# A change to a kernel

A Trainium2 kernel in Tile. Each change is traced through the code before it is run; then its result is given, and at the end why.

## The inputs

The reference program's inputs, by name, type and shape:

~~~text
x: float32 [8, 128, 64, 64]
L0_conv_off_w: float32 [27, 128, 3, 3]
L0_conv_off_b: float32 [27]
L0_conv_w: float32 [128, 128, 3, 3]
L0_conv_b: float32 [128]
L0_conv_gamma: float32 [128]
L0_conv_beta: float32 [128]
L1_conv_gate_w: float32 [4, 128]
L1_conv_gate_b: float32 [4]
L1_conv_gate_bias: float32 [4]
L1_conv_expert_w: float32 [4, 128, 128, 3, 3]
L1_conv_expert_b: float32 [4, 128]
L1_conv_shared_w: float32 [128, 128, 3, 3]
L1_conv_shared_b: float32 [128]
~~~

## The kernel

This version passes the check below. Parts that the changes do not touch are left out, as marked.

~~~python
from contextlib import ExitStack
import concourse.bass as bass
import concourse.tile as tile
from concourse import mybir
from concourse._compat import with_exitstack
from concourse.masks import make_identity
F32 = mybir.dt.float32
I32 = mybir.dt.int32
AF = mybir.ActivationFunctionType
ALU = mybir.AluOpType
AX = mybir.AxisListType
PSUM = bass.MemoryType.PSUM
DRAM = bass.MemoryType.DRAM
P = 128
H = W = 64
HW = H * W
HP = WP = H + 2
TAPS = 9
NT = HW // P
CH = 512
NCH = HW // CH
TPC = CH // P
TH = NT // 2
NQ = HP * WP // P
TQ = 4
MARGIN = WP + 1
NE = 4
TOPK = 2
GN_EPS = 1e-5
BN_EPS = 1e-5
REACH = 2
NR = 2 * REACH + 1
T = 4
Q = T + 2 * REACH
HALF = Q * Q
NCOL = 15
NROW = H // T
NB = NROW // 2
GT = 3
NGR = NCOL // GT
M = 3 * T
WB = W + 2
ROWPAD = REACH
NQI = H + 2 * ROWPAD
XSTEP = TAPS * T
YSTEP = TAPS * W
GROW = NR * YSTEP
EARLY = 2
BLOCK = "block"
OFF_AT = 16
XROW = (NCOL + 1) * T * XSTEP
JROW = Q * XROW
PLANE = 3 * WB
ROW = 3 * PLANE
# ... lines 55 to 73 left out
):
    nc = tc.nc
    B = x.shape[0]
    const = ctx.enter_context(tc.tile_pool(name="const", bufs=1))
    small = ctx.enter_context(tc.tile_pool(name="small", bufs=2))
    dram = ctx.enter_context(tc.tile_pool(name="dram", bufs=1, space=DRAM))
    gsel = const.tile([P, 32, 4], F32, name="gsel")
# ... lines 81 to 90 left out
    nhalf = const.tile([P, 1], F32, name="nhalf")
    nc.gpsimd.memset(nhalf, -0.5)
    db_sb = const.tile([P, 1], F32, name="db_sb")
    gamma_sb = const.tile([P, 1], F32, name="gamma_sb")
    beta_sb = const.tile([P, 1], F32, name="beta_sb")
    ydram = [dram.tile([P, HW], F32, name=f"yd{b}") for b in range(B)]
    ymv = const.tile([P, 2], F32, name="ymv")
    def rsqrt(dst, var, eps):
        ve = small.tile([P, 1], F32, name="ve")
        nc.vector.tensor_scalar(ve, var, eps, None, ALU.add)
        nc.gpsimd.tensor_tensor(dst, ve, nhalf, ALU.pow)
    def group_affine(ps_s, stats, scale=None, shift=None):
        mv = small.tile([P, 2], F32, name="mv")
        nc.vector.bn_aggr(mv, stats)
        pm = ps_s.tile([P, 4], F32, name="pm", tag="pss")
        nc.tensor.matmul(pm[:, 0:1], lhsT=gsel, rhs=mv[:, 0:1], start=True, stop=True)
        d = small.tile([P, 1], F32, name="d")
        nc.vector.tensor_tensor(d, mv[:, 0:1], pm[:, 0:1], ALU.subtract)
        e = small.tile([P, 1], F32, name="e")
        nc.vector.scalar_tensor_tensor(e, d, d, mv[:, 1:2], ALU.mult, ALU.add)
        pv = ps_s.tile([P, 4], F32, name="pv", tag="pss")
        nc.tensor.matmul(pv[:, 0:1], lhsT=gsel, rhs=e, start=True, stop=True)
        gm = small.tile([P, 1], F32, name="gm")
        nc.vector.tensor_tensor(gm, mv[:, 0:1], d, ALU.subtract)
        if scale is None:
            scale = small.tile([P, 1], F32, name="scale")
            shift = small.tile([P, 1], F32, name="shift")
        rsqrt(scale, pv[:, 0:1], GN_EPS)
        nc.vector.scalar_tensor_tensor(shift, gm, -1.0, scale, ALU.mult, ALU.mult)
        pooled = small.tile([P, 1], F32, name="pooled")
        nc.vector.tensor_tensor(pooled, d, scale, ALU.mult)
        return scale, shift, pooled
    def clear_border(t):
        nc.gpsimd.memset(t[:, 0, :], 0.0)
        nc.gpsimd.memset(t[:, HP - 1, :], 0.0)
        nc.gpsimd.memset(t[:, 1 : HP - 1, 0:1], 0.0)
        nc.gpsimd.memset(t[:, 1 : HP - 1, WP - 1 : WP], 0.0)
    def padded(pool, name):
        t = pool.tile([P, HP, WP], F32, name=name)
        clear_border(t)
        return t
    rowwise = [dram.tile([H, 27, W], F32, name=f"rowwise{b}") for b in range(B)]
    colwise = [dram.tile([TAPS, W, H], F32, name=f"colwise{b}") for b in range(B)]
    tables_y, tables_x = (
        [dram.tile([n], F32, name=f"tab{a}{i}") for i in range(2)]
# ... lines 136 to 138 left out
    steps = const.tile([P, NR], F32, name="steps")
    for r in range(NR):
        nc.gpsimd.memset(steps[:, r : r + 1], float(REACH - r))
    ones_r = const.tile([P, 1], F32, name="ones_r")
# ... lines 143 to 145 left out
    most = const.tile([P, B], F32, name="most")
    pads = [const.tile([P, NQI, W], F32, name=f"pad{i}") for i in range(2)]
    count_i = const.tile([1, 1], I32, name="count_i")
    def dense():
        with ExitStack() as st:
            st.enter_context(tc.manual_schedule())
            a1 = st.enter_context(tc.tile_pool(name="d1", bufs=1))
            a2 = st.enter_context(tc.tile_pool(name="d2", bufs=2))
            a3 = st.enter_context(tc.tile_pool(name="d3", bufs=2))
            a6 = st.enter_context(tc.tile_pool(name="d6", bufs=4))
            ps_c = st.enter_context(tc.tile_pool(name="ps_c", bufs=1, space=PSUM))
            ps_q = st.enter_context(tc.tile_pool(name="ps_q", bufs=3, space=PSUM))
            ps_y = st.enter_context(tc.tile_pool(name="ps_y", bufs=1, space=PSUM))
            picked = [a1.tile([P, NCOL, 2, Q, Q], F32, name=f"picked{i}") for i in range(2)]
# ... lines 160 to 162 left out
            offw_sb = a1.tile([P, TAPS, 32], F32, name="offw_sb")
            nc.gpsimd.memset(offw_sb[:, :, 27:32], 0.0)
            offu_sb = [a1.tile([P, 3, 32], F32, name=f"offu_sb{i}") for i in range(2)]
            offb_sb = a1.tile([P, 1], F32, name="offb_sb")
            nc.gpsimd.memset(offb_sb, 0.0)
            ident = a1.tile([P, P], F32, name="ident")
# ... lines 169 to 173 left out
            nudge = a1.tile([P, 2], F32, name="nudge")
# ... lines 175 to 183 left out
            combos = [a1.tile([P, H // 2, W], F32, name=f"combo{i}") for i in range(2)]
# ... lines 185 to 193 left out
            x_wts = [a1.tile([P, XROW], F32, name=f"xwts{i}") for i in range(3)]
            y_wts = [a1.tile([P, T, 3, W, 3], F32, name=f"ywts{i}") for i in range(2)]
            for t in y_wts:
                nc.gpsimd.memset(t, 0.0)
            samples = [a1.tile([P, 31, 3, WB], F32, name=f"samples{i}") for i in range(2)]
            dw_sb = a1.tile([P, TAPS, P], F32, name="dw_sb")
            ystats = a1.tile([P, B, NB + 1, 6], F32, name="ystats")
            ymvs = a1.tile([P, B, 2], F32, name="ymvs")
            count_f = a1.tile([1, 1], F32, name="count_f")
            nc.scalar.activation(count_f, nhalf[0:1], AF.Sigmoid)
            xts, ss, late = {}, {}, []
            bands = [(b, j) for b in range(B) for j in range(NB)]
            def pause(n):
                for _ in range(n):
                    yield
            def load_image(b):
                if b >= B:
                    return
                for q in range(4):
                    rows = slice(16 * q, 16 * q + 16)
                    nc.sync.dma_start(
                        out=pads[b % 2][:, ROWPAD + 16 * q : ROWPAD + 16 * q + 16],
                        in_=x[b].rearrange("c (h w) -> c h w", w=W)[:, rows],
                    )
                    yield from pause(4)
            def tables(b):
                if b == B:
                    return
                pad = pads[b % 2]
                yield from pause(12)
                stats = small.tile([P, NCH, 6], F32, name="stats")
                part = [
# ... lines 226 to 228 left out
                for c in range(NCH):
                    nc.vector.bn_stats(stats[:, c, :], part[c])
                    yield from pause(2)
                mv = small.tile([P, 2], F32, name="mv")
                nc.vector.bn_aggr(mv, stats)
                yield BLOCK
                pm = ps_c.tile([P, CH], F32, name="pm", tag="pc")
                nc.tensor.matmul(pm[:, 0:1], lhsT=gsel, rhs=mv[:, 0:1], start=True, stop=True)
                yield from pause(2)
                d = small.tile([P, 1], F32, name="d")
                nc.vector.tensor_tensor(d, mv[:, 0:1], pm[:, 0:1], ALU.subtract)
                ev = small.tile([P, 1], F32, name="e")
                nc.vector.scalar_tensor_tensor(ev, d, d, mv[:, 1:2], ALU.mult, ALU.add)
                gm = small.tile([P, 1], F32, name="gm")
                nc.vector.tensor_tensor(gm, mv[:, 0:1], d, ALU.subtract)
                yield BLOCK
                pv = ps_c.tile([P, CH], F32, name="pv", tag="pc")
                nc.tensor.matmul(pv[:, 0:1], lhsT=gsel, rhs=ev, start=True, stop=True)
                yield from pause(2)
                ve = small.tile([P, 1], F32, name="ve")
                nc.vector.tensor_scalar(ve, pv[:, 0:1], GN_EPS, None, ALU.add)
                yield from pause(3)
                scale = small.tile([P, 1], F32, name="scale")
                nc.gpsimd.tensor_tensor(scale, ve, nhalf, ALU.pow)
                yield from pause(8)
                shift = small.tile([P, 1], F32, name="shift")
                nc.vector.scalar_tensor_tensor(shift, gm, -1.0, scale, ALU.mult, ALU.mult)
                yield
                for c in range(0, NCH, 2):
# ... lines 258 to 260 left out
                    )
                    yield from pause(2)
                yield from pause(2)
                om = a1.tile([P, 2, HW // 4], F32, name="om", tag="om")
                omr = om[:, 0]
# ... lines 266 to 268 left out
                def combine(j):
# ... lines 270 to 273 left out
                    for half in range(2):
# ... lines 275 to 281 left out
                        )
                        yield from pause(2)
                combo_of = {1: combos[0], 2: combos[1], 0: combos[0], 3: combos[1]}
                weight_of = {
# ... lines 286 to 288 left out
                def tap(j, kx):
                    if kx == 1:
                        pcs[j] = ps_c.tile([P, CH], F32, name="pc", tag="pc")
                    lo, hi = max(0, 1 - kx), min(W, W + 1 - kx)
                    for q in range(4):
                        nc.tensor.matmul(
# ... lines 295 to 299 left out
                            start=(kx == 1), stop=(kx == 2),
                            skip_group_check=True,
                        )
                def taken(j):
                    return pcs.pop(j).rearrange("p (t w) -> p t w", w=W)
                def block(j):
                    yield BLOCK
                    for kx in (1, 0, 2):
                        tap(j, kx)
                    yield from pause(2)
                for j in (1, 2):
                    yield from combine(j)
# ... lines 312 to 323 left out
                yield
                by_rows = omr.rearrange("p (h w) -> p h w", w=W)
                turned = omc.rearrange("p w h -> p h w")
                if b:
                    nc.scalar.copy(turned, by_rows)
                else:
                    nc.scalar.copy(turned[:, 0 : H // 8], by_rows[:, 0 : H // 8])
                    nc.vector.tensor_copy(turned[:, H // 8 :], by_rows[:, H // 8 :])
                yield from pause(4)
                for j in range(4):
                    (nc.sync if b or j % 2 == 0 else nc.scalar).dma_start(
                        out=rowwise[b][H // 4 * j : H // 4 * (j + 1)].rearrange("h s w -> s h w"),
                        in_=omr[32 * j : 32 * j + 27].rearrange("p (h w) -> p h w", w=W),
                    )
                    (nc.gpsimd if b or j % 2 == 0 else nc.sync).dma_start(
                        out=colwise[b][:, :, H // 4 * j : H // 4 * (j + 1)],
                        in_=omc[32 * j + 9 : 32 * j + 18],
                    )
                nc.vector.tensor_reduce(
                    most[:, b : b + 1], omr, AX.X, ALU.max, apply_absolute_value=True
                )
                if b == 0:
                    for g in range(2):
                        pick(g)
                yield from pause(14)
                by_row = rowwise[b].rearrange("h (t k u) w -> h t k (u w)", t=3, k=3)
                for k in range(3):
                    lo, hi = max(0, k - 1), min(H, H + k - 1)
                    places = [(slice(lo, hi), slice(lo + 1 - k, hi + 1 - k), k)]
                    if k == 2:
                        places.append((slice(0, 1), slice(0, 1), 0))
                    if k == 0:
                        places.append((slice(H - 1, H), slice(H - 1, H), 2))
                    for outs, parts, v in places:
                        nc.sync.dma_start(out=raw_off[parts, v], in_=by_row[outs, 0::2, k])
                        parts = slice(W + parts.start, W + parts.stop)
                        (nc.gpsimd if b or k == 1 else nc.scalar).dma_start(
                            out=raw_off[parts, v, 0].rearrange("p (u h) -> p u h", u=3),
                            in_=colwise[b][k::3].rearrange("s w h -> w s h")[outs],
                        )
                if b == 0:
                    for _ in pixels(0):
                        pass
                yield from pause(30)
                def moved(side, t, *dims):
                    one = raw_off[sides[side], 0, t, 0:1]
                    step = {"v": [6 * W, 3], "j": [1, W], "u": [W + 1, 3]}
                    return bass.AP(
                        tensor=one.tensor, offset=one.offset - 1,
                        ap=[list(one.ap[0])] + [step[d] for d in dims],
                    )
                by_y, by_mask = (
                    t.rearrange("p (v j u) -> p v j u", v=3, u=3) for t in (dist[sides[0]], mask)
                )
                by_x = dist[sides[1]].rearrange("p (j u v) -> p j u v", v=3, u=3)
                for i in range(2):
                    nc.vector.tensor_scalar(
                        raw_off[:, 2 * i, 0], raw_off[:, 2 * i, 0], nudge[:, i : i + 1],
                        None, ALU.add,
                    )
                nc.vector.tensor_copy(by_y, moved(0, 0, "v", "j", "u"))
                nc.vector.tensor_copy(by_y[:, :, 0, 0], raw_off[sides[0], :, 0, 2 * W])
                nc.vector.tensor_copy(by_y[:, :, W - 1, 2], raw_off[sides[0], :, 0, W - 1])
                yield from pause(2)
                nc.vector.tensor_copy(by_x, moved(1, 0, "j", "u", "v"))
                nc.vector.tensor_copy(by_x[:, 0, 0], raw_off[sides[1], :, 0, 2 * W])
                nc.vector.tensor_copy(by_x[:, W - 1, 2], raw_off[sides[1], :, 0, W - 1])
                yield from pause(2)
                def tent(one, d, i, parts):
                    nc.scalar.activation(one, d, AF.Abs, bias=steps[parts, i : i + 1])
                    yield
                    nc.scalar.activation(one, one, AF.Relu, bias=1.0, scale=-1.0)
# ... lines 396 to 408 left out
                ):
                    nc.scalar.activation(out_, in_, AF.Sigmoid)
                yield from pause(2)
                work = a1.tile([P, NR, YSTEP], F32, name="work", tag="om")
                def store_y(i, n):
                    nc.sync.dma_start(
                        out=bass.AP(
                            tensor=y_table[b].tensor,
                            offset=y_table[b].offset + i * GROW + (NR - 1 - i) * YSTEP,
                            ap=[[GROW, H], [GROW - YSTEP, n], [1, YSTEP]],
                        ),
                        in_=work[sides[0], i : i + n],
                    )
                def edges(i):
                    for first, slot, left in ((0, NCOL * T, 0), (W - 2, NCOL * T + 2, W - Q)):
                        for c in range(2):
                            q = first + c + i - REACH - left
                            if 0 <= q < Q:
                                yield first + c, q, slot + c
                def to_table(engine, first, step, part):
                    engine.dma_start(
                        out=bass.AP(
                            tensor=x_table[b].tensor,
                            offset=x_table[b].offset + first,
                            ap=[[step, part.shape[0]], [JROW, part.shape[1]], [1, XSTEP]],
                        ),
                        in_=part,
                    )
                def store_x(i, j0, engines):
                    by_rows = work[W:P, i, j0 * XSTEP :].rearrange("p (j k) -> p j k", k=XSTEP)
                    parts = [
                        (slice(2 + c, W - 2, T), c + i, c, T * XSTEP) for c in range(T)
                    ]
                    pairs = {}
                    for w, q, slot in edges(i):
                        pairs.setdefault(w // T, []).append((w, q, slot))
                    for at in pairs.values():
                        w, q, slot = at[0]
                        parts.append((slice(w, w + len(at)), q, slot, XROW + XSTEP))
                    for k, (rows, q, slot, step) in enumerate(parts):
                        to_table(
                            engines[k % len(engines)],
                            j0 * JROW + q * XROW + slot * XSTEP, step, by_rows[rows],
                        )
                def store_early(j0, engines):
                    def block(rows, tents, j):
                        return early_x[rows, tents, j * XSTEP : (j + 1) * XSTEP]
                    k = 0
                    for j in range(j0, j0 + 2):
                        at = x_table[b].offset + j * JROW
                        for c in range(T):
                            engines[k % len(engines)].dma_start(
                                out=bass.AP(
                                    tensor=x_table[b].tensor,
                                    offset=at + c * XROW + c * XSTEP,
                                    ap=[[T * XSTEP, NCOL], [XROW, NR], [1, XSTEP]],
                                ),
                                in_=block(slice(2 + c, W - 2, T), slice(0, NR), j),
                            )
                            k += 1
                        for w in (0, 1, W - 2, W - 1):
                            mine = [
                                (i, q, slot) for i in range(NR) for v, q, slot in edges(i)
                                if v == w
                            ]
                            i, q, slot = mine[0]
                            engines[k % len(engines)].dma_start(
                                out=bass.AP(
                                    tensor=x_table[b].tensor,
                                    offset=at + q * XROW + slot * XSTEP,
                                    ap=[[0, 1], [XROW, len(mine)], [1, XSTEP]],
                                ),
                                in_=block(slice(w, w + 1), slice(i, i + len(mine)), j),
                            )
                            k += 1
                def masked(i):
                    nc.vector.tensor_tensor(work[0:W, i], work[0:W, i], mask, ALU.mult)
                if b:
                    for i in range(NR):
                        yield from tent(work[:, i], dist, i, slice(0, P))
                        yield from pause(5)
                        masked(i)
                        store_x(i, 0, (nc.sync,))
                        yield from pause(4)
                    store_y(0, NR)
                    return
                store_early(0, (nc.gpsimd, nc.gpsimd, nc.sync))
                load_x(0, nc.gpsimd, ((0, 8 * T), (NCOL * T, 4), (8 * T, 7 * T)))
                for i in range(NR):
                    for _ in tent(work[:, i], dist, i, slice(0, P)):
                        pass
                    masked(i)
                    store_y(i, 1)
                for k in range(2 * T):
                    load_y(0, k, nc.scalar if k % 2 else nc.sync)
                store_early(2, (nc.gpsimd,))
                load_x(1, nc.gpsimd)
                for k in range(2 * T):
                    load_y(1, k, nc.gpsimd)
                for i in range(NR):
                    store_x(i, 2 * EARLY, (nc.sync,))
            def load_y(g, k, engine):
                if g >= len(bands):
                    return
                b, j = bands[g]
                h, r = divmod(k, T)
                at = HALF * h + r * Q
                engine.dma_start(
                    out=y_wts[g % 2][at : at + NR * Q, r].rearrange("p a b c -> p (a b c)"),
                    in_=bass.AP(
                        tensor=y_table[b].tensor,
                        offset=y_table[b].offset + (2 * T * j + k) * GROW + (NR - 1) * YSTEP,
                        ap=[[GROW - YSTEP, NR], [0, Q], [1, YSTEP]],
                    ),
                )
# ... lines 524 to 539 left out
            def pick(g):
                b, j = bands[g]
                for h in range(2):
                    one = pads[b % 2][:, 2 * T * j + T * h : 2 * T * j + T * h + 1, 0:1]
                    nc.vector.tensor_copy(
                        picked[g % 2][:, :, h],
                        bass.AP(
                            tensor=one.tensor, offset=one.offset,
                            ap=[list(one.ap[0]), [T, NCOL], [W, Q], [1, Q]],
                        ),
                    )
            def pixels(g):
                xts[g] = a2.tile([P, NCOL, P], F32, name="xt")
                for c0 in range(0, NCOL, 4):
                    n = min(4, NCOL - c0)
                    pt = ps_c.tile([P, 4, P], F32, name="pt", tag="pc")
                    for c in range(n):
                        nc.tensor.transpose(
                            pt[:, c],
                            picked[g % 2][:, c0 + c].rearrange("p h y x -> p (h y x)"),
                            ident,
                        )
                    nc.scalar.copy(xts[g][:, c0 : c0 + n], pt[:, 0:n])
                    yield
            def width(q):
                return GT * T + 2 * (q in (0, NGR - 1))
            def weights(n):
                if n >= len(bands) * NGR:
                    return
                g, q = divmod(n, NGR)
                s = a6.tile([P, M, 3 * (GT * T + 2)], F32, name="s")
                by_x = x_wts[g % 3].rearrange("p (c m x) -> p m c x", m=M, x=3)
                by_y = y_wts[g % 2].rearrange("p r y w x -> p (r y) w x")
                main = GT * T * q
                parts = [(2 * (q == 0), main, 2 + main, GT * T)]
                if q == 0:
                    parts.append((0, NCOL * T, 0, 2))
                if q == NGR - 1:
                    parts.append((GT * T, NCOL * T + 2, W - 2, 2))
                for at, c, w, k in parts:
                    nc.vector.tensor_tensor(
                        s[:, :, 3 * at : 3 * (at + k)].rearrange("p m (c x) -> p m c x", x=3),
                        by_x[:, :, c : c + k], by_y[:, :, w : w + k], ALU.mult,
                    )
                ss[n] = s
            def sample(n):
                g, q = divmod(n, NGR)
                s, wide = ss.pop(n), 3 * width(q)
                pq = ps_q.tile([P, 2, CH], F32, name="pq")
                by_m = pq[:, :, 0 : M * wide].rearrange("p h (m k) -> p h m k", m=M)
                at = 0
                for c in range(GT * q, GT * q + GT):
                    k = 3 * (T + 2 * (c in (0, NCOL - 1)))
                    for h in range(2):
                        rows = slice(HALF * h, HALF * h + HALF)
                        nc.tensor.matmul(
                            by_m[:, h, :, at : at + k],
                            lhsT=xts[g][rows, c],
                            rhs=s[rows, :, at : at + k],
                            start=True, stop=True,
                        )
                    at += k
                t = samples[g % 2]
                one = t[:, 6:7, 0, 0:1]
                first = 0 if q == 0 else 2 + GT * T * q
                nc.scalar.copy(
                    bass.AP(
                        tensor=one.tensor, offset=one.offset + first,
                        ap=[
                            list(one.ap[0]), [M * PLANE, 2], [PLANE, M], [WB + 1, 3],
                            [1, width(q)],
                        ],
                    ),
                    by_m.rearrange("p h m (a x) -> p h m x a", x=3),
                )
                by_h = t[:, 6:30].rearrange("p (h m) x w -> p h m x w", h=2)
                if q == 0:
                    nc.vector.tensor_copy(by_h[:, :, :, 2, 1], by_m[..., 0])
                if q == NGR - 1:
                    nc.vector.tensor_copy(by_h[:, :, :, 0, W], by_m[..., wide - 1])
            def close(g):
                j = bands[g][1]
                t = samples[g % 2]
                inner = slice(1, W + 1)
                if j == 0:
                    nc.vector.tensor_copy(t[:, 5, :, inner], t[:, 6, :, inner])
                if j == NB - 1:
                    nc.vector.tensor_copy(t[:, 30, :, inner], t[:, 29, :, inner])
                else:
                    nc.vector.tensor_copy(
                        samples[(g + 1) % 2][:, 2:6, :, inner], t[:, 26:30, :, inner]
                    )
            def conv(g):
                b, j = bands[g]
                o = 2 * T * j - 1
                spans = (
                    [(0, 7)] if j == 0 else [(o, 8)] if j < NB - 1 else [(o, 5), (o + 5, 4)]
                )
                for e, (o, n) in enumerate(spans):
                    py = ps_y.tile([P, CH], F32, name="py")[:, 0 : n * W]
                    for i in range(TAPS):
                        yy, xx = divmod(i, 3)
                        m = 3 * (o + 1 - yy - 2 * T * j + 2) + yy
                        nc.tensor.matmul(
                            py,
                            lhsT=dw_sb[:, 3 * (2 - yy) + 2 - xx],
                            rhs=samples[g % 2][:, m : m + 3 * n - 2 : 3, xx, 1 : W + 1],
                            start=(i == 0), stop=(i == TAPS - 1),
                        )
                        yield
                    y = a3.tile([P, CH], F32, name="y")[:, 0 : n * W]
                    nc.scalar.activation(y, py, AF.Identity, bias=db_sb)
                    late.append((nc.vector.bn_stats, ystats[:, b, j + e, :], y))
                    nc.sync.dma_start(out=ydram[b][:, o * W : (o + n) * W], in_=y)
            STATS = 30
            made, later = tables(0), tables(1)
            for _ in load_image(0):
                pass
            raw = combos[0].rearrange("p h w -> p (h w)")
            raw_w = raw[:, 0 : TAPS * 27].rearrange("p (k s t) -> p k s t", s=3, t=TAPS)
            raw_b = raw[0:1, TAPS * 27 : TAPS * 27 + 27].rearrange("p (s t) -> p s t", t=TAPS)
            nc.sync.dma_start(out=raw_w.rearrange("p k s t -> p k (s t)"), in_=off_w)
            nc.sync.dma_start(out=raw_b.rearrange("p s t -> p (s t)"), in_=off_b)
            reversed_w = offw_sb[:, :, 0:27].rearrange("p k (s t) -> p k s t", t=TAPS)
            offb_row = raw[0:1, TAPS * 30 : TAPS * 33]
            reversed_b = offb_row.rearrange("p (s t) -> p s t", t=TAPS)
            for k in range(TAPS):
                nc.scalar.copy(reversed_w[:, :, :, k], raw_w[:, :, :, TAPS - 1 - k])
            for k in range(TAPS):
                nc.scalar.copy(reversed_b[:, :, k], raw_b[:, :, TAPS - 1 - k])
            for j in range(4):
                nc.sync.dma_start(out=offb_sb[32 * j : 32 * j + 27], in_=offb_row)
            for t in tables_x:
                nc.sync.dma_start(
                    out=t.rearrange("(p n) -> p n", p=P),
                    in_=y_wts[1].rearrange("p r y w x -> p (r y w x)"),
                )
            def reach():
                near = a1.tile([P, B], F32, name="near")
                nc.vector.tensor_scalar(near, most, float(REACH), None, ALU.is_lt)
                pn = ps_c.tile([P, CH], F32, name="pn", tag="pc")[:, 0:B]
                nc.tensor.matmul(pn[0:1], lhsT=ones_r, rhs=near, start=True, stop=True)
                nc.vector.tensor_reduce(count_f, pn[0:1], AX.X, ALU.add)
                nc.vector.tensor_copy(count_i, count_f)
            u1, u2 = offu_sb
            nc.gpsimd.tensor_tensor(u2, offw_sb[:, 0:3], offw_sb[:, 6:9], ALU.add)
            nc.gpsimd.tensor_tensor(u1, u2, offw_sb[:, 3:6], ALU.add)
            nc.gpsimd.tensor_tensor(u2, u2, offw_sb[:, 3:6], ALU.subtract)
            for u in offu_sb:
                nc.scalar.activation(u, u, AF.Copy, scale=0.5)
            nc.sync.dma_start(out=dw_sb, in_=dw)
            for t, src in ((db_sb, db), (gamma_sb, gamma), (beta_sb, beta)):
                nc.sync.dma_start(out=t, in_=src)
            for _ in load_image(1):
                pass
            for _ in made:
                pass
            for _ in range(STATS):
                next(later)
            AHEAD = 3
            for n in range(AHEAD):
                weights(n)
            made = later
            loads, asked = iter(()), False
            PIXELS, BLOCKS = (0, 1, 5, 6), (3, 8)
            def put_off():
                for f, *args in late:
                    f(*args)
                late.clear()
            def tick():
                nonlocal asked
                next(loads, None)
                if not asked:
                    asked = next(made, None) == BLOCK
            for g in range(len(bands) + 1):
                b, j = bands[g] if g < len(bands) else (B, 0)
                if j == NB - 2:
                    for _ in made:
                        pass
                    asked = False
                    made = tables(b + 2) if b + 2 < B else iter(())
                turned = pixels(g + 1) if g + 1 < len(bands) else iter(())
                for q in range(NGR):
                    if g < len(bands):
                        weights(g * NGR + q + AHEAD)
                        sample(g * NGR + q)
                        if q == 0:
                            load_x(g + 2, nc.gpsimd)
                        if q in (2, 3):
                            for k in range(T * (q - 2), T * (q - 1)):
                                load_y(g + 2, k, nc.gpsimd)
                    if q == 1:
                        put_off()
                    tick()
                taps = conv(g - 1) if g else iter(())
                twice = 2 if g and bands[g - 1][1] == NB - 1 else 1
                for done, _ in enumerate(taps):
                    part, odd = divmod(done, twice)
                    if odd == 0 and part in PIXELS:
                        next(turned, None)
                    if odd == 0 and part in BLOCKS and asked:
                        asked = False
                        tick()
                    for _ in range((2 if twice == 1 else 1) + (done % 2 or g < NB)):
                        tick()
                    if odd == 0 and part == 4:
                        if g + 2 < len(bands):
                            pick(g + 2)
                        if j == NB - 3:
                            loads = load_image(b + 2)
                for _ in turned:
                    pass
                if g == 0:
                    pick(2)
                if g < len(bands):
                    late.append((close, g))
                xts.pop(g - 1, None)
                if j == 1 and b:
                    nc.vector.bn_aggr(ymvs[:, b - 1], ystats[:, b - 1])
                if (b, j) == (B - 1, 1):
                    reach()
            put_off()
            nc.vector.bn_aggr(ymvs[:, B - 1], ystats[:, B - 1])
            mstats = a1.tile([P, 6], F32, name="mstats")
            nc.vector.bn_stats(mstats, ymvs[:, :, 0])
            vsum = a1.tile([P, 1], F32, name="vsum")
            nc.vector.tensor_reduce(vsum, ymvs[:, :, 1], AX.X, ALU.add)
            nc.vector.bn_aggr(ymv, mstats)
# ... lines 768 to 770 left out
    def general():
        with ExitStack() as st:
            a1 = st.enter_context(tc.tile_pool(name="g1", bufs=1))
            a2 = st.enter_context(tc.tile_pool(name="g2", bufs=2))
            gp = st.enter_context(tc.tile_pool(name="gp", bufs=8))
            ap4 = st.enter_context(tc.tile_pool(name="ap4", bufs=4))
            gdram = st.enter_context(tc.tile_pool(name="gdram", bufs=1, space=DRAM))
            ps_s = st.enter_context(tc.tile_pool(name="ps_s", bufs=1, space=PSUM))
            ps_o = st.enter_context(tc.tile_pool(name="ps_o", bufs=1, space=PSUM))
            ps_x = st.enter_context(tc.tile_pool(name="ps_x", bufs=1, space=PSUM))
            ps_t = st.enter_context(tc.tile_pool(name="ps_t", bufs=2, space=PSUM))
            ps_y = st.enter_context(tc.tile_pool(name="ps_y", bufs=2, space=PSUM))
            ystats = a1.tile([P, B * NCH, 6], F32, name="ystats")
            ident = a1.tile([P, P], F32, name="ident")
            make_identity(nc, ident)
            offw_sb = a1.tile([P, TAPS, 27], F32, name="offw_sb")
# ... lines 787 to 791 left out
            base = a1.tile([P, NT, 27], F32, name="base")
            gi = a1.tile([P, NT, 3, 3], I32, name="gi", tag="fl_i")
            bb = a1.tile([P, 27], F32, name="bb")
# ... lines 795 to 801 left out
            gj = a1.tile([P, NT, 3, 3], I32, name="gj", tag="fl_i")
# ... lines 803 to 812 left out
            tables = [gdram.tile([MARGIN + HP * WP, 4 * P], F32, name=f"table{i}") for i in range(2)]
            views = [t.rearrange("r (s c) -> r s c", c=P) for t in tables]
            rest = HP * WP - NQ * P
            zeros = a1.tile([MARGIN, P], F32, name="zeros")
# ... lines 817 to 825 left out
            dw_sb = a1.tile([P, TAPS, P], F32, name="dw_sb")
            nc.sync.dma_start(out=dw_sb, in_=dw)
            def prepare(b, made):
# ... lines 829 to 832 left out
                stats = small.tile([P, NCH, 6], F32, name="stats")
# ... lines 834 to 840 left out
                wts = a2.tile([P, NT, TAPS, 4], F32, name="wts")
                idx = a2.tile([P, NT, TAPS], I32, name="idx")
                for h in range(2):
                    po = ps_o.tile([P, TH, 27], F32, name="po")
                    for c in range(TH // TPC):
                        pc = ps_o.tile([27, CH], F32, name="pc")
# ... lines 847 to 856 left out
                        oc = a2.tile([27, CH], F32, name="oc", bufs=1)
# ... lines 858 to 864 left out
                    om = a1.tile([P, TH, 27], F32, name="om")
# ... lines 866 to 870 left out
                    fl_i = a1.tile([P, TH, 18], I32, name="fl_i")
                    nc.vector.tensor_copy(fl_i, pos)
                    fl = a1.tile([P, TH, 18], F32, name="fl")
                    nc.vector.tensor_copy(fl, fl_i)
                    up = a1.tile([P, TH, 18], F32, name="up")
# ... lines 876 to 880 left out
                    lin = a1.tile([P, TH, TAPS], F32, name="lin")
# ... lines 882 to 885 left out
                    wy = a1.tile([P, TH, 18], F32, name="wy")
                    nc.vector.tensor_tensor(wy[:, :, 0:9], up[:, :, 0:9], msk, ALU.mult)
                    nc.vector.tensor_tensor(wy[:, :, 9:18], pos[:, :, 0:9], msk, ALU.mult)
                    for s in range(4):
                        dy, dx = divmod(s, 2)
                        nc.vector.tensor_tensor(
                            wts[:, ts, :, s],
                            wy[:, :, 9 * dy : 9 * dy + 9],
                            (pos if dx else up)[:, :, 9:18],
                            ALU.mult,
                        )
# ... lines 897 to 899 left out
                for q in range(0, NQ, TQ):
                    n = min(TQ, NQ - q)
                    tq = a2.tile([P, TQ, P], F32, name="tq")
                    for q4 in range(0, n, 4):
                        n4 = min(4, n - q4)
                        px = ps_x.tile([P, 4, P], F32, name="px")
# ... lines 906 to 916 left out
            def sample(b, wts, idx, between):
                for g in range(NCH):
                    py = ps_y.tile([P, CH], F32, name="py")
                    for k in range(TAPS):
                        pt = ps_t.tile([P, TPC, P], F32, name="pt")
                        for j in range(TPC):
                            t = g * TPC + j
                            quad = gp.tile([P, 4 * P], F32, name="quad")
# ... lines 925 to 930 left out
                            acc = ap4.tile([P, P], F32, name="acc")
# ... lines 932 to 940 left out
                        val = ap4.tile([P, CH], F32, name="val", bufs=2)
# ... lines 942 to 945 left out
                    y = a2.tile([P, CH], F32, name="yg")
                    nc.scalar.activation(y, py, AF.Identity, bias=db_sb)
                    nc.vector.bn_stats(ystats[:, b * NCH + g, :], y)
                    nc.sync.dma_start(out=ydram[b][:, g * CH : (g + 1) * CH], in_=y)
                    next(between, None)
                    next(between, None)
            made = {}
            for _ in prepare(0, made):
                pass
            for b in range(B):
                between = prepare(b + 1, made) if b + 1 < B else iter(())
                sample(b, *made.pop(b), between)
                for _ in between:
                    pass
            nc.vector.bn_aggr(ymv, ystats)
    def layer1():
        yscale = small.tile([P, 1], F32, name="yscale")
        rsqrt(yscale, ymv[:, 1:2], BN_EPS)
        nc.vector.tensor_tensor(yscale, yscale, gamma_sb, ALU.mult)
        yshift = small.tile([P, 1], F32, name="yshift")
        nc.vector.tensor_tensor(yshift, ymv[:, 0:1], yscale, ALU.mult)
        nc.vector.tensor_tensor(yshift, beta_sb, yshift, ALU.subtract)
        with ExitStack() as st:
            st.enter_context(tc.manual_schedule())
            b1 = st.enter_context(tc.tile_pool(name="b1", bufs=1))
            b2 = st.enter_context(tc.tile_pool(name="b2", bufs=2))
            ps_s = st.enter_context(tc.tile_pool(name="ps_s", bufs=1, space=PSUM))
            ps_m = st.enter_context(tc.tile_pool(name="ps_m", bufs=7, space=PSUM))
            NG = 4
            TR = H // 2 // NG
            ident = b1.tile([P, P], F32, name="ident")
# ... lines 977 to 981 left out
            lower = b1.tile([P, NE, NE], F32, name="lower")
# ... lines 983 to 990 left out
            x1s = inside[0], b1.tile([P, HW], F32, name="x1")
            xts = inside[1], b1.tile([P, HW], F32, name="xt")
            def load(b):
                if b >= B:
                    return
                x1, xt = x1s[b % 2], xts[b % 2]
                for q in range(4):
                    part = slice(q * HW // 4, (q + 1) * HW // 4)
                    nc.sync.dma_start(out=x1[:, part], in_=ydram[b][:, part])
                    nc.sync.dma_start(out=xt[:, part], in_=x[b, :, part])
                loaded[b] = x1, xt
            load(0)
            sw_sb = b1.tile([P, TAPS, P], F32, name="sw_sb")
            ew_sb = b1.tile([P, NE, TAPS, P], F32, name="ew_sb")
            gw_sb = b1.tile([P, NE], F32, name="gw_sb")
            gb_sb = b1.tile([P, NE], F32, name="gb_sb")
            gbias_sb = b1.tile([P, NE], F32, name="gbias_sb")
            eb_sb = b1.tile([P, NE], F32, name="eb_sb")
            sb_sb = b1.tile([P, 1], F32, name="sb_sb")
# ... lines 1010 to 1020 left out
            def prepare(b, made):
                x1, xt = loaded.pop(b)
                stats = small.tile([P, NCH, 6], F32, name="stats")
                for c in range(NCH + 2):
                    if c < NCH:
                        y = x1[:, c * CH : (c + 1) * CH]
                        nc.scalar.activation(y, y, AF.Relu, bias=yshift, scale=yscale)
                        adder = nc.gpsimd if b or c % 2 == 0 else nc.vector
                        adder.tensor_tensor(y, y, xt[:, c * CH : (c + 1) * CH], ALU.add)
                    if c > 1:
# ... lines 1031 to 1034 left out
                mv = small.tile([P, 2], F32, name="mv")
                nc.vector.bn_aggr(mv, stats)
                yield
                pm = ps_s.tile([P, 4], F32, name="pm", tag="pss")
                nc.tensor.matmul(pm[:, 0:1], lhsT=gsel, rhs=mv[:, 0:1], start=True, stop=True)
                yield
                d = small.tile([P, 1], F32, name="d")
                nc.vector.tensor_tensor(d, mv[:, 0:1], pm[:, 0:1], ALU.subtract)
                ev = small.tile([P, 1], F32, name="e")
                nc.vector.scalar_tensor_tensor(ev, d, d, mv[:, 1:2], ALU.mult, ALU.add)
                gm = small.tile([P, 1], F32, name="gm")
                nc.vector.tensor_tensor(gm, mv[:, 0:1], d, ALU.subtract)
                yield
                pv = ps_s.tile([P, 4], F32, name="pv", tag="pss")
                nc.tensor.matmul(pv[:, 0:1], lhsT=gsel, rhs=ev, start=True, stop=True)
                yield
                scale = small.tile([P, 1], F32, name="scale")
                rsqrt(scale, pv[:, 0:1], GN_EPS)
                yield
                shift = small.tile([P, 1], F32, name="shift")
                nc.vector.scalar_tensor_tensor(shift, gm, -1.0, scale, ALU.mult, ALU.mult)
                pooled = small.tile([P, 1], F32, name="pooled")
                nc.vector.tensor_tensor(pooled, d, scale, ALU.mult)
                inv = small.tile([P, 1], F32, name="inv")
                nc.vector.reciprocal(inv, scale)
                def normalise(c):
                    nc.scalar.activation(
                        pad2[:, 1 + 8 * c : 9 + 8 * c, 1 : W + 1],
                        x1[:, c * CH : (c + 1) * CH].rearrange("p (h w) -> p h w", w=W),
                        AF.Identity, bias=shift, scale=scale,
                    )
                yield
                pg = ps_s.tile([P, NE], F32, name="pg", tag="pss")
                nc.tensor.matmul(
                    pg, lhsT=pooled.to_broadcast([P, P]), rhs=gw_sb, start=True, stop=True
                )
                normalise(0)
                yield
                score = small.tile([P, NE], F32, name="score")
# ... lines 1074 to 1077 left out
                biased = small.tile([P, NE], F32, name="biased")
# ... lines 1079 to 1081 left out
                ahead = small.tile([P, NE, NE], F32, name="ahead")
                nc.vector.tensor_tensor(ahead, others, mine, ALU.is_equal)
                nc.vector.tensor_tensor(ahead, ahead, lower, ALU.mult)
                more = small.tile([P, NE, NE], F32, name="more")
# ... lines 1086 to 1089 left out
                rank = small.tile([P, NE], F32, name="rank")
                nc.vector.tensor_reduce(rank, ahead, AX.X, ALU.add)
                wd = small.tile([P, NE], F32, name="wd")
# ... lines 1093 to 1095 left out
                tot = small.tile([P, 1], F32, name="tot")
# ... lines 1097 to 1099 left out
                mb = small.tile([P, NE], F32, name="mb")
                nc.vector.tensor_tensor(mb, eb_sb, wd, ALU.mult)
                bmix = small.tile([P, 1], F32, name="bmix")
# ... lines 1103 to 1106 left out
                vs = [b1.tile([P, 4 * TR, WP], F32, name="v", bufs=6) for _ in range(NG)]
                def transform(g, which, engine):
# ... lines 1109 to 1113 left out
                    elif which == 2:
                        engine.tensor_tensor(v[:, 3 * TR :], even, odd, ALU.subtract)
                    else:
                        engine.tensor_tensor(
                            v[:, 0 : 2 * TR], pad2[:, r : r + 2 * TR],
                            pad2[:, r + 2 : r + 2 * TR + 2], ALU.subtract,
                        )
                wmix = b2.tile([P, 3, 3, P], F32, name="wmix")
                u1 = b2.tile([P, 3, P], F32, name="u1")
                u2 = b2.tile([P, 3, P], F32, name="u2")
                if b == 0:
# ... lines 1125 to 1127 left out
                    transform(0, 2, nc.gpsimd)
                for kx in range(3) if b == 0 else (slice(0, 3),):
                    part = wmix[:, :, kx]
                    for e in range(NE):
                        nc.vector.scalar_tensor_tensor(
                            part, experts[:, e, :, kx], wd[:, e : e + 1],
                            part if e else shared[:, :, kx], ALU.mult, ALU.add,
                        )
                        if b:
                            normalise(4 + e)
                            yield
                    if b or kx == 1:
                        nc.vector.scalar_tensor_tensor(
                            wmix[:, 1, 1], ident, inv, wmix[:, 1, 1], ALU.mult, ALU.add
# ... lines 1142 to 1149 left out
                for g in range(NG):
                    if b or g:
                        transform(g, 1, nc.vector)
                        transform(g, 2, nc.vector)
# ... lines 1154 to 1158 left out
            while 0 not in made:
                next(first)
            for b in range(B):
                load(b + 2)
                ahead_of = prepare(b + 1, made) if b + 1 < B else iter(())
                vs, us, bmix = made.pop(b)
                for g in range(NG):
                    yo = b2.tile([P, TR, 2, W], F32, name="yo")
                    part = {}
                    def collect(j, pc, g=g, b=b, yo=yo, part=part, bmix=bmix):
                        if j == 1:
                            part["t"] = b2.tile([P, TR, W], F32, name="t1")
                            nc.scalar.activation(part["t"], pc, AF.Identity, bias=bmix, scale=0.5)
                        elif j == 2:
                            for name, sign in (("s", 0.5), ("d", -0.5)):
                                part[name] = b2.tile([P, TR, W], F32, name=name + "12")
# ... lines 1175 to 1177 left out
                        elif j == 0:
                            nc.vector.tensor_tensor(yo[:, :, 0], pc, part["s"], ALU.add)
                        else:
                            nc.vector.tensor_tensor(yo[:, :, 1], part["d"], pc, ALU.subtract)
                            n = 2 * TR * W
# ... lines 1183 to 1186 left out
                    def product(j, kx, pc):
                        rows = {
                            0: slice(0, 2 * TR, 2), 1: slice(2 * TR, 3 * TR),
                            2: slice(3 * TR, 4 * TR), 3: slice(1, 2 * TR, 2),
                        }[j]
                        nc.tensor.matmul(
                            pc, lhsT=us[j][:, kx], rhs=vs[g][:, rows, kx : kx + W],
                            start=(kx == 0), stop=(kx == 2),
                        )
                    order = (1, 2, 0, 3)
                    pcs = {}
                    if b == g == 0:
                        pcs = {j: ps_m.tile([P, TR, W], F32, name="pc") for j in order}
# ... lines 1200 to 1202 left out
                    for j in order:
                        pc = pcs.get(j)
                        if pc is None:
                            pc = ps_m.tile([P, TR, W], F32, name="pc")
# ... lines 1207 to 1212 left out
                        if b == 0:
                            next(first, None)
                        for _ in range(3 if j == 3 else 2):
                            next(ahead_of, None)
                for _ in ahead_of:
                    pass
            for f, *args in todo:
                f(*args)
# ... lines 1221 to 1226 left out
def kernel(**inputs):
# ... lines 1228 to 1252 left out
    ]
    nc = _bacc.Bacc("TRN2", target_bir_lowering=False, num_devices=1)
    arrays, args = {}, []
    for name, v in laid:
        v = _np.ascontiguousarray(v)
        arrays[f"in_{name}_dram"] = v
        args.append(
            nc.dram_tensor(
# ... lines 1261 to 1263 left out
    args.append(
        nc.dram_tensor(
# ... lines 1266 to 1273 left out
~~~

## The check

Each version is built for the chip and then run in the instruction-level simulator with its race detector on. The run must end, and the outputs must be finite and agree with the reference within bounds. A version can fail by a data race, a semaphore race, a deadlock, NaN or inf, wrong values, a read of memory that it has not written, or a refusal by the build. The simulator fills memory that was never written with NaN and refuses most reads of bytes that still belong to an earlier tile. Tile gives a tile its slot at its first write; tiles of one tag take their slots in the order in which the code first writes them, while other ready work may be reordered; a deadlock over slots is found when the kernel is built.

## Change 1, to the kernel above

~~~diff
--- before.py
+++ after.py
@@ -345,7 +345,7 @@
                 if b == 0:
                     for g in range(2):
                         pick(g)
-                yield from pause(14)
+                yield from pause(12)
                 by_row = rowwise[b].rearrange("h (t k u) w -> h t k (u w)", t=3, k=3)
                 for k in range(3):
                     lo, hi = max(0, k - 1), min(H, H + k - 1)
@@ -364,7 +364,7 @@
                 if b == 0:
                     for _ in pixels(0):
                         pass
-                yield from pause(30)
+                yield from pause(20)
                 def moved(side, t, *dims):
                     one = raw_off[sides[side], 0, t, 0:1]
                     step = {"v": [6 * W, 3], "j": [1, W], "u": [W + 1, 3]}
@@ -486,10 +486,10 @@
                 if b:
                     for i in range(NR):
                         yield from tent(work[:, i], dist, i, slice(0, P))
-                        yield from pause(5)
+                        yield from pause(3)
                         masked(i)
-                        store_x(i, 0, (nc.sync,))
-                        yield from pause(4)
+                        store_x(i, 0, (nc.sync, nc.sync, nc.gpsimd))
+                        yield from pause(2)
                     store_y(0, NR)
                     return
                 store_early(0, (nc.gpsimd, nc.gpsimd, nc.sync))
@@ -612,15 +612,12 @@
                     ),
                     by_m.rearrange("p h m (a x) -> p h m x a", x=3),
                 )
-                by_h = t[:, 6:30].rearrange("p (h m) x w -> p h m x w", h=2)
-                if q == 0:
-                    nc.vector.tensor_copy(by_h[:, :, :, 2, 1], by_m[..., 0])
-                if q == NGR - 1:
-                    nc.vector.tensor_copy(by_h[:, :, :, 0, W], by_m[..., wide - 1])
             def close(g):
                 j = bands[g][1]
                 t = samples[g % 2]
                 inner = slice(1, W + 1)
+                nc.vector.tensor_copy(t[:, 6:30, 2, 1], t[:, 6:30, 0, 0])
+                nc.vector.tensor_copy(t[:, 6:30, 0, W], t[:, 6:30, 2, W + 1])
                 if j == 0:
                     nc.vector.tensor_copy(t[:, 5, :, inner], t[:, 6, :, inner])
                 if j == NB - 1:
@@ -730,7 +727,6 @@
                                 load_y(g + 2, k, nc.gpsimd)
                     if q == 1:
                         put_off()
-                    tick()
                 taps = conv(g - 1) if g else iter(())
                 twice = 2 if g and bands[g - 1][1] == NB - 1 else 1
                 for done, _ in enumerate(taps):
@@ -740,7 +736,7 @@
                     if odd == 0 and part in BLOCKS and asked:
                         asked = False
                         tick()
-                    for _ in range((2 if twice == 1 else 1) + (done % 2 or g < NB)):
+                    for _ in range(3 + (g < NB) if twice == 1 else 1 + done % 2):
                         tick()
                     if odd == 0 and part == 4:
                         if g + 2 < len(bands):
~~~

### Trace

1. The diff, in order.
 - `pause(14)` becomes `pause(12)`, and `pause(30)` becomes `pause(20)`: yield counts in `tables`.
 - In the `if b:` branch, `pause(5)`/`pause(4)` become 3/2, and `store_x` gets engines `(nc.sync, nc.sync, nc.gpsimd)`: reads of `work`, writes to `x_table`.
 - `sample` loses two VectorE copies from PSUM `pq` (pool `ps_q`) to `samples`.
 - `close` gains two VectorE copies inside `samples[g % 2]`.
 - The `tick()` at the end of each `q` trip goes.
 - Ticks per conv tap become `3 + (g < NB) if twice == 1 else 1 + done % 2`. These pace `made`, which uses `ps_c`, tag `pc`, `bufs=1`.

2. Do the new copies in `close` fetch the same elements? `WB` = 66 and `PLANE` = 198. The ScalarE copy steps `WB + 1` = 67 per x, so sample (w, x) lands in plane x, column w + x.
 - Formerly, column 1 of plane 2 took `by_m[..., 0]`, which is w = 0, x = 0, now at `t[:, 6:30, 0, 0]`.
 - Formerly, column 64 of plane 0 took `by_m[..., wide - 1]`. At q = 4, `first` = 50 and width = 14, so a = 13, x = 2: plane 2, column 50 + 13 + 2 = 65 = `W + 1`.
 
 The 24 rows 6:30 are h times M = 2 × 12. The values and shapes agree, and the last column index is 65 of 66.

3. Are those source bytes written, and are the copies early enough? q = 0 writes column 0 of plane 0, and q = 4 writes column 65 of plane 2. `late.append((close, g))` follows all five trips, `put_off()` runs at q == 1 of trip g + 1, and `conv(g)` starts after that loop. Inside `close` the new copies stand before the copies of row 6 to 5 and of rows 26:30 to 2:6, so the halo receives the corrected columns. The last band is covered too, since trip g = `len(bands)` also reaches q == 1. Source and destination are SBUF fp32 starting at partition 0, with disjoint elements, so the Trainium skill's warning about partly overlapping two-port copies does not bite. The ScalarE-to-VectorE dependency is on a tile that Tile tracks.

4. Does losing the VectorE reads of `pq` lose an order? Only ScalarE reads `pq` now, after the matmuls, and the slot is released by that reader. The removed waits guarded the removed reads alone.

5. `store_x` with GpSimd as a third issuer: the sources are slices of `work` after `tent` and `masked`; GpSimd reading SBUF by DMA is legal. The Trainium skill says DMAs are ordered by completion semaphores and not by queue, and Tile places a wait for each dependency on `x_table` and `work`. The last use of `x_table` for image b − 2 and the next `load_x` remain separate tracked accesses. No changed address.

6. Could faster or slower pacing make `tables(b + 2)` read its pad before the load is issued? `load_image` begins after part 4 of the trip j == NB − 3, with NB = 8. Parts 5 to 8 give 12 ticks for g ≥ 8, or 16 for g < 8; the DMAs are emitted at ticks 1, 5, 9 and 13. `tables` starts in the following trip with `pause(12)`, so its first `bn_stats` is at its 13th step. `tick` calls `next(loads, None)` first. The load is issued earlier in every case.

7. Does a block opened at part 3 or 8 find its reader before the next `pixels` step? For the printed statistics blocks, the tick at `BLOCKS` emits the matmul and stops at the first yield of `pause(2)`; two more ticks reach the reader. In the steady state part 8 now gives 3 ticks, formerly 2. Part 3 gives 3, with 3 more at part 4, before `PIXELS` part 5. With `twice == 2`, parts have 1 + 2 = 3 ticks, as before, since g < NB is then false. These ticks suffice. The lines after `block(j)` are partly left out, but no tick count after a block shrinks here.

8. That leaves the first trip, where a generator is already under way. Where does `later = tables(1)` stand after `for _ in range(STATS): next(later)` with `STATS = 30`?
 - `pause(12)` takes steps 1 to 12.
 - `NCH` = 4096 // 512 = 8 statistics with `pause(2)` take steps 13 to 28.
 - Step 29 emits `bn_aggr` and stops at `yield BLOCK`.
 - Step 30 emits `pm = ps_c.tile(..., tag="pc")` with its matmul and stops at the first yield of `pause(2)`.
 
 So when `made = later` is set, the only `pc` slot holds `pm`. Its reader, `nc.vector.tensor_tensor(d, mv[:, 0:1], pm[:, 0:1], ALU.subtract)`, has not been emitted. The edited pauses come later in `tables` and do not alter this count. `asked` starts False.

9. What emits that reader in trip g = 0? Before the change, q = 0 gave the second pause yield and q = 1 emitted `d`, so `pm` was finished. After the change the q loop has no tick. `taps = conv(g - 1) if g else iter(())` is empty at g = 0, so the tap loop gives none either. The trip j == NB − 2, which drains `made`, comes only at g = 6. Hence trip 0 takes zero steps of `made`.

10. What does trip 0 write into `ps_c`? `turned = pixels(g + 1)` is `pixels(1)`, drained by `for _ in turned: pass`. Its first step makes `pt = ps_c.tile([P, 4, P], ..., tag="pc")` and transposes into it. With `bufs=1`, this first write needs the slot of `pm`, whose release depends on `d`, later in the code.

11. Can `d` run anyway? It lies on VectorE after trip 1's q loop, at the first taps of `conv(0)`. Before it, trip 1 issues `weights(8)` to `weights(12)`. Pool `d6` has four slots for `s`, so `weights(9)` needs the slot of `s` number 5. That is read by `sample(5)`, whose TensorE matmuls stand behind the transposes of `pixels(1)`. The Trainium skill says TensorE matmuls start and complete in program order and the VectorE queue is strict FIFO. The block is under `tc.manual_schedule()`, so the written order is what the engines get.

12. The cycle is: transposes of `pixels(1)` wait for the release of `pm`; that waits for `d` on VectorE; `d` stands behind `weights(9)`; that waits for `sample(5)` on TensorE; that stands behind the transposes. No printed line between step 30 and `pixels(1)` emits the reader. The later `asked` logic never comes into play.

13. Weighing: the border copies, the stores and the steady-state pacing close. The first trip leaves a one-slot PSUM tag held across a new writer, with its reader after that writer, on every schedule that keeps the written order. A deadlock over slots, found when the kernel is built, is the expected first failure. The residual doubt is whether the builder might move `d` ahead.

Verdict before the run: it deadlocks (chance of passing: 5 in 100).

### Result

The version deadlocked.

~~~text
DeadlockException: Deadlock detected!
Tile pt_585 (needed by I-586, InstMatmult from kernel.py::557) is waiting for a slot of tag 'pc' of pool 'ps_c' (bufs=1); all of that tag's slots are held by pm_513.
Tile s_622 (needed by I-623, InstTensorTensor from kernel.py::580) is waiting for a slot of tag 's' (without tag= or offset=, a tile's tag is its name) of pool 'd6' (bufs=4); all of that tag's slots are held by s_545, s_560, s_574, s_610.
If the tiles on a line above must be live at the same time, raise bufs= for their tag or give some of them another tag.
  line 1265, in kernel: with _tile.TileContext(nc) as tc:
~~~

## Trying a fix

Steps 8 to 12 of the trace found this fault: pm_513 is the `pm` of `tables(1)` made at step 30, pt_585 the `pt` of `pixels(1)`, and s_622 the tile of `weights(9)` behind the four held `s` tiles. `STATS` must stop before `yield BLOCK`.

~~~diff
--- before.py
+++ after.py
@@ -649,5 +649,5 @@
                     late.append((nc.vector.bn_stats, ystats[:, b, j + e, :], y))
                     nc.sync.dma_start(out=ydram[b][:, o * W : (o + n) * W], in_=y)
-            STATS = 30
+            STATS = 28
             made, later = tables(0), tables(1)
             for _ in load_image(0):
~~~

Twelve pauses and eight statistics with two yields each make 28 steps, so `pm` is not yet made in trip 0. The first tick of `conv(0)` meets `BLOCK`; part 3 then opens `pm` and four further ticks reach `d` before `pixels` steps at part 5. Part 8 does the same for `pv`. The remaining risk is a later `block(j)` whose reader stands in left-out lines, though ticks after each block did not shrink. Chance of passing: 88 in 100.

The patched version passed the check.

The pass confirms that 28 steps remove the slot cycle; the patched version was not run on a chip. The patch cures the fault, keeps the whole change, and gives up `pm`'s start ahead of trip 0. "must stop before `yield BLOCK`" is false: 32 steps reach `d`, and ticks in trip 0 would serve too. "ticks after each block did not shrink" is false from part 8; the `block(j)` doubt rests on left-out lines.

## Why change 1 failed

The rule comes from the message: a one-slot tag takes no new tile until its holder's last reader is done, and by the code that reader must not stand, in its engine's order, behind work that waits for the tag's next first write. A reader written after that write is not by itself a deadlock: in the message `s_610`, the tile of `weights(8)`, has its slot although it is written after the stuck `pt_585`.

In the kernel before the change the same 30 steps stood. The ticks at q = 0 and q = 1 of trip 0 protected them, by emitting `d` ahead of `pixels(1)`.

On a chip. The build stops while the instructions are being ordered, so no program exists and nothing reaches a chip.

The trace in hindsight. The verdict before the run was right, and by the real cause. Steps 8 to 12 decided it. The message prints both waits; the TensorE and VectorE links between them come from the code.

Step 7 is false in "no tick count after a block shrinks here". From a block at part 8 to the next trip's part 0 the ticks with `twice == 1` were 2 + 5 = 7 for g ≥ 8, and 3 + 5 = 8 for g < 8, since five `q` ticks followed. They are now 3 and 4. With `twice == 2` they were 3 + 5 = 8 and are now 3. The printed statistics blocks need two, so its conclusion holds for them. For `block(j)` the code's answer rests on left-out lines; the patched version, which keeps these counts, passed.

The result settles step 13's doubt: `d` was not moved ahead.

To carry over. When a change removes or moves generator ticks, count from the priming steps which tiles already hold a tag's slots. Check that the reader which frees a slot is emitted before the next writer that needs it, or at least that nothing ahead of that reader on its engine waits for that writer, above all in a first trip whose inner loop is empty.
